# Histogram with ten key columns per step, and clearing only the parts of the edge table that the scatter can leave unwritten

A Trainium2 kernel in raw Bass, reviewed for correctness before it was run.

## The reference

~~~python
import numpy as np
import jax
import jax.numpy as jnp
def _softmax(x, axis=-1):
    return jax.nn.softmax(x, axis=axis)
def _gelu(x):
    return jax.nn.gelu(x, approximate=True)
def _silu(x):
    return jax.nn.silu(x)
def _sigmoid(x):
    return jax.nn.sigmoid(x)
def _layernorm(x, axis=-1, eps=1e-05):
    m = jnp.mean(x, axis=axis, keepdims=True)
    v = jnp.var(x, axis=axis, keepdims=True)
    return (x - m) / jnp.sqrt(v + eps)
def _scatter_add(tgt, idx, src, axis=0):
    return tgt.at[idx].add(src)
def _segment_sum(src, seg, n):
    return jax.ops.segment_sum(src, seg, n)
kernel_name = 'mk_gnn_resnorm_d2_gnn_r8_ecbd0f'
def setup_inputs(seed: int=0):
    np.random.seed(seed)
    _w = jnp.asarray
    def _rec_inputs():
        import jax
        import jax.numpy as jnp
        _gk = jax.random.key(seed)
        x = -0.000202 + 1 * jax.random.normal(jax.random.fold_in(_gk, 1), (12500, 64), jnp.float32)
        src = jax.random.randint(jax.random.fold_in(_gk, 2), (200000,), 0, 12500, jnp.int32)
        dst = jax.random.randint(jax.random.fold_in(_gk, 3), (200000,), 0, 12500, jnp.int32)
        _o = jnp.argsort(dst, stable=True)
        src = src[_o]
        dst = dst[_o]
        edge_attr_64 = 3.07312e-05 + 1.00008 * jax.random.normal(jax.random.fold_in(_gk, 11), (200000, 64), jnp.float32)
        edge_attr_64_n2 = 3.07312e-05 + 1.00008 * jax.random.normal(jax.random.fold_in(_gk, 12), (200000, 64), jnp.float32)
        edge_attr_64_n3 = 3.07312e-05 + 1.00008 * jax.random.normal(jax.random.fold_in(_gk, 13), (200000, 64), jnp.float32)
        return (x, src, dst, edge_attr_64, edge_attr_64_n2, edge_attr_64_n3)
    x, src, dst, edge_attr_64, edge_attr_64_n2, edge_attr_64_n3 = _rec_inputs()
    def _L0_gnn_setup():
        import jax, jax.numpy as jnp
        import numpy as np
        N = 12500
        E = 150000
        IN = 64
        H = 64
        OUT = 64
        def _demo_layer(h, src, dst, deg_pos, inv_deg, Wg, Wl, Ws, b):
            g = h @ Wg
            neigh_mean = jax.ops.segment_sum(h[dst], src, num_segments=h.shape[0]) * inv_deg[:, None]
            extra = neigh_mean @ Wl + h @ Ws
            out = g + deg_pos[:, None] * extra + b
            return jax.nn.elu(out)
        key = jax.random.key(seed)
        ks = jax.random.split(key, 12)
        x = jax.random.normal(ks[0], (N, IN), dtype=jnp.float32)
        edge_index = jax.random.randint(ks[1], (2, E), 0, N)
        def w(k, i, o):
            return jax.random.normal(k, (i, o), dtype=jnp.float32) * (1.0 / np.sqrt(i))
        return {'x': x, 'edge_index': edge_index, 'Wg1': w(ks[2], IN, H), 'Wl1': w(ks[3], IN, H), 'Ws1': w(ks[4], IN, H), 'b1': jnp.zeros((H,), jnp.float32), 'Wg2': w(ks[5], H, H), 'Wl2': w(ks[6], H, H), 'Ws2': w(ks[7], H, H), 'b2': jnp.zeros((H,), jnp.float32), 'Wgo': w(ks[8], H, OUT), 'Wlo': w(ks[9], H, OUT), 'Wso': w(ks[10], H, OUT), 'bo': jnp.zeros((OUT,), jnp.float32)}
    _L0_gnn_all = _L0_gnn_setup()
    _L0_gnn_in = {k: v for k, v in _L0_gnn_all.items() if k in ('Wg1', 'Wl1', 'Ws1', 'b1', 'Wg2', 'Wl2', 'Ws2', 'b2', 'Wgo', 'Wlo', 'Wso', 'bo')}
    del _L0_gnn_all
    def _L1_gnn_setup():
        import jax, jax.numpy as jnp
        import numpy as np
        N_NODES = 12500
        N_EDGES = 62500
        D_NODE = 64
        D_EDGE = 64
        D_TIME = 64
        D_OUT = 64
        key = jax.random.key(seed)
        ks = jax.random.split(key, 10)
        key_dim = D_NODE + D_TIME + D_EDGE
        m2_dim = D_NODE + D_TIME + D_OUT
        return {'node_feature': jax.random.normal(ks[0], (N_NODES, D_NODE), jnp.float32), 'edge_index': jax.random.randint(ks[1], (N_EDGES, 2), 0, N_NODES, jnp.int64), 'edge_feature': jax.random.normal(ks[2], (N_EDGES, D_EDGE), jnp.float32), 'src_time_features': jax.random.normal(ks[3], (N_EDGES, D_TIME), jnp.float32), 'edge_time': jax.random.normal(ks[4], (N_EDGES, D_TIME), jnp.float32), 'W1': jax.random.normal(ks[5], (D_OUT, key_dim), jnp.float32) / np.sqrt(key_dim), 'b1': jnp.zeros((D_OUT,), jnp.float32), 'W2': jax.random.normal(ks[6], (D_OUT, m2_dim), jnp.float32) / np.sqrt(m2_dim), 'b2': jnp.zeros((D_OUT,), jnp.float32)}
    _L1_gnn_all = _L1_gnn_setup()
    _L1_gnn_in = {k: v for k, v in _L1_gnn_all.items() if k in ('W1', 'b1', 'W2', 'b2')}
    del _L1_gnn_all
    return {'x': x, 'src': src, 'dst': dst, 'edge_attr_64': edge_attr_64, 'edge_attr_64_n2': edge_attr_64_n2, 'edge_attr_64_n3': edge_attr_64_n3, 'L0_gnn_Wg1': _L0_gnn_in['Wg1'], 'L0_gnn_Wl1': _L0_gnn_in['Wl1'], 'L0_gnn_Ws1': _L0_gnn_in['Ws1'], 'L0_gnn_b1': _L0_gnn_in['b1'], 'L0_gnn_Wg2': _L0_gnn_in['Wg2'], 'L0_gnn_Wl2': _L0_gnn_in['Wl2'], 'L0_gnn_Ws2': _L0_gnn_in['Ws2'], 'L0_gnn_b2': _L0_gnn_in['b2'], 'L0_gnn_Wgo': _L0_gnn_in['Wgo'], 'L0_gnn_Wlo': _L0_gnn_in['Wlo'], 'L0_gnn_Wso': _L0_gnn_in['Wso'], 'L0_gnn_bo': _L0_gnn_in['bo'], 'L1_gnn_W1': _L1_gnn_in['W1'], 'L1_gnn_b1': _L1_gnn_in['b1'], 'L1_gnn_W2': _L1_gnn_in['W2'], 'L1_gnn_b2': _L1_gnn_in['b2']}
def reference(x, src, dst, edge_attr_64, edge_attr_64_n2, edge_attr_64_n3, L0_gnn_Wg1, L0_gnn_Wl1, L0_gnn_Ws1, L0_gnn_b1, L0_gnn_Wg2, L0_gnn_Wl2, L0_gnn_Ws2, L0_gnn_b2, L0_gnn_Wgo, L0_gnn_Wlo, L0_gnn_Wso, L0_gnn_bo, L1_gnn_W1, L1_gnn_b1, L1_gnn_W2, L1_gnn_b2):
    import jax
    import jax.numpy as jnp
    def _L0_gnn_ref(x, edge_index, Wg1, Wl1, Ws1, b1, Wg2, Wl2, Ws2, b2, Wgo, Wlo, Wso, bo):
        import jax, jax.numpy as jnp
        import numpy as np
        N = 12500
        E = 150000
        IN = 64
        H = 64
        OUT = 64
        def _demo_layer(h, src, dst, deg_pos, inv_deg, Wg, Wl, Ws, b):
            g = h @ Wg
            neigh_mean = jax.ops.segment_sum(h[dst], src, num_segments=h.shape[0]) * inv_deg[:, None]
            extra = neigh_mean @ Wl + h @ Ws
            out = g + deg_pos[:, None] * extra + b
            return jax.nn.elu(out)
        src, dst = (edge_index[0], edge_index[1])
        n = x.shape[0]
        deg = jax.ops.segment_sum(jnp.ones(src.shape[0], x.dtype), src, num_segments=n)
        deg_pos = jnp.where(deg > 0, jnp.float32(1.0), jnp.float32(0.0))
        inv_deg = deg_pos / jnp.maximum(deg, 1.0)
        h = _demo_layer(x, src, dst, deg_pos, inv_deg, Wg1, Wl1, Ws1, b1)
        h = _demo_layer(h, src, dst, deg_pos, inv_deg, Wg2, Wl2, Ws2, b2)
        return _demo_layer(h, src, dst, deg_pos, inv_deg, Wgo, Wlo, Wso, bo)
    def _L1_gnn_ref(node_feature, edge_index, edge_feature, src_time_features, edge_time, W1, b1, W2, b2):
        import jax, jax.numpy as jnp
        import numpy as np
        N_NODES = 12500
        N_EDGES = 62500
        D_NODE = 64
        D_EDGE = 64
        D_TIME = 64
        D_OUT = 64
        N = node_feature.shape[0]
        ei = jnp.concatenate([edge_index, edge_index[:, ::-1]], axis=0)
        ef = jnp.concatenate([edge_feature, edge_feature], axis=0)
        stf = jnp.concatenate([src_time_features, src_time_features], axis=0)
        et = jnp.concatenate([edge_time, edge_time], axis=0)
        time_unit = src_time_features[0:1]
        node_id = jnp.arange(N, dtype=ei.dtype)
        ei = jnp.concatenate([ei, jnp.stack([node_id, node_id], axis=1)], axis=0)
        ef = jnp.concatenate([ef, jnp.zeros((N, ef.shape[1]), ef.dtype)], axis=0)
        stf = jnp.concatenate([stf, jnp.tile(time_unit, (N, 1))], axis=0)
        et = jnp.concatenate([et, jnp.tile(time_unit, (N, 1))], axis=0)
        node_i = ei[:, 0]
        node_j = ei[:, 1]
        src_vec = jnp.concatenate([node_feature[node_i], stf], axis=1)
        seg_sum = jax.ops.segment_sum(src_vec, node_i, num_segments=N)
        cnt = jax.ops.segment_sum(jnp.ones((node_i.shape[0], 1), src_vec.dtype), node_i, num_segments=N)
        source_node_vec = seg_sum / jnp.maximum(cnt, 1.0)
        target_vec = jnp.concatenate([node_feature[node_j], ef, et], axis=1)
        neighbor_emb = target_vec @ W1.T + b1
        neighbors_sum = jax.nn.relu(jax.ops.segment_sum(neighbor_emb, node_i, num_segments=N))
        out = jnp.concatenate([neighbors_sum, source_node_vec], axis=1) @ W2.T + b2
        return out
    edge_index = jnp.stack([src, dst])
    edge_index_t = jnp.stack([src, dst], axis=1)
    x = _layernorm(x + _L0_gnn_ref(x, edge_index, L0_gnn_Wg1, L0_gnn_Wl1, L0_gnn_Ws1, L0_gnn_b1, L0_gnn_Wg2, L0_gnn_Wl2, L0_gnn_Ws2, L0_gnn_b2, L0_gnn_Wgo, L0_gnn_Wlo, L0_gnn_Wso, L0_gnn_bo), axis=-1)
    x = _layernorm(x + _L1_gnn_ref(x, edge_index_t, edge_attr_64, edge_attr_64_n2, edge_attr_64_n3, L1_gnn_W1, L1_gnn_b1, L1_gnn_W2, L1_gnn_b2), axis=-1)
    return x
_drawn_inputs = setup_inputs
def setup_inputs(seed=0):
    import zlib
    import numpy as np
    out = dict(_drawn_inputs(seed))
    spreads = {'L0_gnn_b1': (0.0, 0.1),
     'L0_gnn_b2': (0.0, 0.1),
     'L0_gnn_bo': (0.0, 0.1),
     'L1_gnn_b1': (0.0, 0.1),
     'L1_gnn_b2': (0.0, 0.29)}
    factors = {}
    for name, (base, spread) in spreads.items():
        noise = np.random.default_rng([zlib.crc32(name.encode()), seed]).standard_normal(out[name].shape)
        drawn = base * np.exp(spread * noise) if base else spread * noise
        out[name] = jnp.asarray(drawn.astype(out[name].dtype))
    for name, factor in factors.items():
        out[name] = (out[name] * factor).astype(out[name].dtype)
    return out
~~~

## The kernel before

This version passed the check below.

Parts that the change does not touch are left out, as marked.

~~~python
from contextlib import ExitStack
import numpy as np
import concourse.bass as bass
from concourse import mybir
ALU = mybir.AluOpType
ACT = mybir.ActivationFunctionType
AX = mybir.AxisListType
F32 = mybir.dt.float32
BF16 = mybir.dt.bfloat16
FP8 = mybir.dt.float8e4
I32 = mybir.dt.int32
P = 128
D = 64
N = 12500
E = 200000
T = -(-N // P)
N_FULL = N // P
N_LAST = N - N_FULL * P
EPS = 1e-5
K = 4
CHUNKS_MAX = (E + (K - 1) * T * T) // K
NB = 32 * -(-((CHUNKS_MAX + T * (P - 1)) // P) // 32)
MV = 8
NG = NB // MV
NQ = NB // 4
TURN = 16
NI = NB // TURN
ZERO = NB * P
SL = K * P
BIG = 1.0e6
COLS = E // P
REST = E - COLS * P
LANES = 5
STEPS = -(-(COLS + 1) // LANES)
KEYG = -(-(COLS + 1) // P)
KEYC = KEYG * P
PB = 11
PBATCHES = COLS // PB
EF, ET, STF, ONE, LS, LD, ROW = 0, D, 2 * D, 3 * D, 3 * D + 1, 3 * D + 2, 3 * D + 4
FEAT = ONE + 1
HW = 3 * D
GW = K * HW
KW = HW + 1
G1W = K * KW + K
A0 = HW // 2
DEG = A0 + D
F0 = DEG + 1
NW = F0 + FEAT
CLEAR = 16
NT = 7
NGROUPS = T // NT
assert STEPS % 6 == 1 and PBATCHES % 3 == 1 and COLS % PB == 0 and NB % (2 * TURN) == 0 and T % NT == 0
assert NB % CLEAR == 0 and STEPS * LANES <= KEYC
def build(nc, x, src, dst, ef, stf, et, Wg1, Wl1, Ws1, b1, Wg2, Wl2, Ws2, b2, Wgo, Wlo, Wso, bo,
          W1t, c1, W2t, c2, out):
    with ExitStack() as ctx:
        early = ExitStack()
        middle = ExitStack()
        def sb(name, shape, dt=F32):
            return ctx.enter_context(nc.sbuf_tensor(name, shape, dt))
        def sb_early(name, shape, dt=F32):
            return early.enter_context(nc.sbuf_tensor(name, shape, dt))
        def sb_middle(name, shape, dt=F32):
            return middle.enter_context(nc.sbuf_tensor(name, shape, dt))
        def sem(name):
            return ctx.enter_context(nc.semaphore(name))
        table = nc.dram_tensor("by_src", ((NB + 1) * SL, ROW), F32).ap()
        table_chunks = table.rearrange("(c k) w -> c (k w)", k=K)
        gb = nc.dram_tensor("gathered", (P * (NB + 1), GW), BF16).ap()
        gb_v = gb.rearrange("(p b) w -> p (b w)", p=P)
        gb1 = nc.dram_tensor("gathered1", (P * (NB + 1), G1W), BF16).ap()
        gb1_v = gb1.rearrange("(p b) w -> p (b w)", p=P)
        oht_d = {k: nc.dram_tensor(f"oht{k}", (P, NB * SL // 2), BF16).ap() for k in (1, 2)}
        tidrow = nc.dram_tensor("tidrow", (KEYC // LANES + 1, LANES * P), BF16).ap()
        ps = ctx.enter_context(nc.psum_tensor("ps", [P, 8, 512], F32))
# ... lines 76 to 89 left out
        bias_n2 = sb("bias_n2", [P, D])
        unit = sb("unit", [P, D])
        inv = sb("inv", [P, T])
        linked = sb("linked", [P, T])
        hring = sb("hring", [P, 8, HW], BF16)
        gidx = sb("gidx", [P, 4, 4], I32)
        iota_row_i = sb_early("iota_row_i", [P, NB], I32)
        iota_part_i = sb_early("iota_part_i", [P, 1], I32)
        iota_row = sb_early("iota_row", [P, P])
        iota_blk = sb_early("iota_blk", [P, NB])
        iota_slot = sb_early("iota_slot", [P, NB])
        bin_lane = sb_early("bin_lane", [P, T, LANES], BF16)
        upper = sb_early("upper", [P, P])
        upper_bf = sb_early("upper_bf", [P, P], BF16)
        keys_i = {k: sb_early(f"keys_i{k}", [P, KEYG, P], I32) for k in "sd"}
        keys_f = sb_early("keys_f", [P, KEYG, P])
        tids = sb_early("tids", [P, KEYG, P], BF16)
        cols_i = sb_early("cols_i", [P, KEYC], I32)
        bits = sb_early("bits", [P, KEYC], I32)
        tid_f = sb_early("tid_f", [P, KEYC])
        tid = {k: sb_early(f"tid_{k}", [P, KEYC], BF16) for k in "sd"}
        meta = sb_early("meta", [P, KEYC, 4])
        pos = sb_early("pos", [P, KEYC], I32)
        prow = sb_early("prow", [P, 3, PB, ROW])
        ppos = sb_early("ppos", [P, 3, PB], I32)
        zeros = sb_early("zeros", [P, K * ROW])
        ohi = sb_early("ohi", [P, 3, T, LANES], BF16)
        ohj = sb_early("ohj", [P, 3, T, LANES], BF16)
        bc = sb_early("bc", [P, 3, LANES * P], BF16)
        oht_e = sb_early("oht_e", [P, 3, LANES * P])
        mask = sb_early("mask", [P, 3, LANES, P], BF16)
        snap = sb_early("snap", [P, 2, T])
        prod = sb_early("prod", [P, 2, LANES, T])
        cc_i = sb_early("cc_i", [P, T], I32)
        cc = {k: sb_early(f"cc{k}", [P, T]) for k in (1, 2)}
        excl = sb_early("excl", [P, T])
        base = {k: sb_early(f"base{k}", [P, T + 1]) for k in (1, 2)}
        base_t = {k: sb_early(f"base_t{k}", [P, T]) for k in (1, 2)}
        step_to = {k: sb_early(f"step_to{k}", [P, T + 1]) for k in (1, 2)}
        rinit = sb_early("rinit", [P, T])
        col = {k: sb_early(f"col{k}", [P, 8]) for k in (1, 2)}
        col_i = sb_early("col_i", [P, 2], I32)
        member = {k: sb_early(f"member{k}", [P, NB]) for k in (1, 2)}
        ended = sb_early("ended", [P, NB])
        thr = {k: sb_early(f"thr{k}", [P, NB]) for k in (1, 2)}
        steps = {k: sb_early(f"steps{k}", [P, NB]) for k in (1, 2)}
# ... lines 136 to 173 left out
            return flat[:, at:at + NT * w].rearrange("p (t k) -> p t k", k=w)
        cats = [in_tiles(flat, u * NT * P, P) for u in range(2)]
        catTs = [in_tiles(flat, (2 + u) * NT * P, P) for u in range(2)]
        nbs = [in_tiles(flat, 4 * NT * P + u * NT * D, D) for u in range(2)]
        hss = xress = [in_tiles(flat, 4 * NT * P + (2 + u) * NT * D, D) for u in range(2)]
        nas = [in_tiles(flat_o, u * NT * D, D) for u in range(2)]
        cats2 = [in_tiles(flat_h, 0, P), in_tiles(loc[1][:, :].bitcast(F32), 0, P)]
        nms = [sb(f"nm{u}", [P, NT, 8]) for u in range(2)]
        s_iota = sem("s_iota")
        s_const = sem("s_const")
        s_zero = sem("s_zero")
        s_clear = sem("s_clear")
        s_pad = sem("s_pad")
        s_load = {k: sem(f"s_load_{k}") for k in "sd"}
        s_keyf = sem("s_keyf")
        s_keyt = sem("s_keyt")
        s_keyr = sem("s_keyr")
        s_tids = sem("s_tids")
        s_tidrow = sem("s_tidrow")
        s_meta = sem("s_meta")
        s_v = sem("s_v")
        s_hoh = sem("s_hoh")
        s_hmm = sem("s_hmm")
        s_prep_v = sem("s_prep_v")
        s_prep_t = sem("s_prep_t")
# ... lines 199 to 217 left out
        vcount = [0]
        def chain(dve, ins):
            vcount[0] += 1
            ins.then_inc(s_v, 1)
            dve.wait_ge(s_v, vcount[0])
        class Wide:
# ... lines 224 to 303 left out
        TAIL_PB = PBATCHES // 3
# ... lines 305 to 315 left out
        ps_o = [ps[:, 4 + 2 * u:6 + 2 * u, :].rearrange("p a (t k) -> p (a t) k", k=P) for u in range(2)]
        def eight(ap):
            return ap.bitcast(FP8)
        def high(ap):
            return ap.bitcast(BF16)
        @block.sync
        def _(sp):
            sp.wait_ge(s_pad, 2)
            for k, a in (("s", src), ("d", dst)):
# ... lines 325 to 328 left out
                sp.dma_start(keys_i[k][0:rest, KEYG - 1, :],
                             a[whole:P * COLS].rearrange("(q p) -> q p", p=P)).then_inc(s_load[k], 16)
                sp.dma_start(keys_i[k][rest:rest + 1, KEYG - 1, 0:REST],
                             a[P * COLS:E].rearrange("(q p) -> q p", q=1)).then_inc(s_load[k], 16)
            sp.wait_ge(s_zero, 1)
            sp.dma_start(gb_v[:, NB * GW:(NB + 1) * GW], zeros[:, :].bitcast(BF16)[:, 0:GW]).then_inc(s_clear, 16)
            sp.dma_start(gb1_v[:, NB * G1W:(NB + 1) * G1W], zeros[:, :].bitcast(BF16)[:, 0:G1W]).then_inc(s_clear, 16)
            clears = table_chunks.rearrange("(b p) w -> p b w", p=P)
            sp.dma_start(clears[:, NB, :], zeros[:, :]).then_inc(s_clear, 16)
            sp.wait_ge(s_tids, 1)
            sp.dma_start(tidrow.rearrange("r c -> (r c)")[0:KEYC * P].rearrange("(g q p) -> q g p", q=P, p=P),
                         tids[:, :, :]).then_inc(s_tidrow, 16)
            for j in range(NB // CLEAR):
                sp.dma_start(clears[:, j * CLEAR:(j + 1) * CLEAR, :],
                             zeros[:, :].unsqueeze(1).to_broadcast([P, CLEAR, K * ROW])).then_inc(s_clear, 16)
            def load(s, use, first=False):
                if not first:
                    sp.wait_ge(s_pout[s], use * (PB * 16))
                sp.nop(nofuse=True)
                cols = bass.ds((3 * use + s) * PB, PB)
                for f, c in ((ef, EF), (et, ET), (stf, STF)):
                    v = f[0:P * COLS].rearrange("(c p) d -> p c d", p=P)
                    sp.dma_start(prow[:, s, :, c:c + D], v[:, cols, :]).then_inc(s_plod[s], 16)
                sp.dma_start(prow[:, s, :, ONE:ROW], meta[:, cols, :]).then_inc(s_plod[s], 16)
            def places(s, use):
                sp.dma_start(ppos[:, s, :], pos[:, bass.ds((3 * use + s) * PB, PB)]).then_inc(s_plod[s], 16)
            AHEAD = -(-3 * PB // LANES)
            sp.wait_ge(s_meta, 1)
# ... lines 357 to 361 left out
            with sp.Fori(1, STEPS // AHEAD) as i:
                for s in range(3):
# ... lines 364 to 367 left out
                    places(s, i)
            sp.wait_ge(s_pos, STEPS)
            with sp.Fori(STEPS // AHEAD, TAIL_PB) as i:
                for s in range(3):
# ... lines 372 to 374 left out
            places(0, TAIL_PB)
            sp.wait_ge(s_pout[1], TAIL_PB * (PB * 16))
            for f, c in ((ef, EF), (et, ET), (stf, STF)):
                sp.dma_start(prow[0:REST, 1, 0, c:c + D], f[P * COLS:E, :]).then_inc(s_prest, 16)
            sp.dma_start(prow[0:REST, 1, 0, ONE:ROW], meta[0:REST, COLS, :]).then_inc(s_prest, 16)
            sp.dma_start(ppos[0:REST, 1, 0:1], pos[0:REST, COLS:COLS + 1]).then_inc(s_prest, 16)
            sp.wait_ge(s_hpad, 1)
            sp.dma_start(acc[:, 0:N_FULL, :], x[0:N_FULL * P].rearrange("(t p) d -> p t d", p=P)).then_inc(s_xload, 16)
            sp.dma_start(acc[0:N_LAST, N_FULL, :], x[N_FULL * P:N, :]).then_inc(s_xload, 16)
            def blocks(ap, first, count, w):
                return ap[:, bass.ds(first * w, count * w)]
            def together(ap):
                return ap.rearrange("p b w -> p (b w)")
            def wide_by_dst(q):
# ... lines 389 to 410 left out
            def spread(q, node):
                def fetch(j, g):
                    sp.dma_start(together(oht_g[:, 4 * g:4 * g + 4, :]), blocks(oht_d[q.k], 4 * j, 4, SL // 2)).then_inc(
                        q.load[g], 16)
                def body(i, last):
                    for g in range(4):
                        j = 4 * i + g
# ... lines 418 to 437 left out
            def features(q):
                def fetch(f, u):
                    sp.dma_start(frows[:, u, :, :].rearrange("p k w -> p (k w)"), clears[:, f, :]).then_inc(feat_row[u], 16)
                def body(i, last):
                    for g in range(4):
                        f = 4 * i + (q.f0 + g)
# ... lines 444 to 462 left out
            with sp.Fori(1, NGROUPS // 2 - 1) as half:
                for u in range(2):
                    sp.wait_ge(node3.done, 2 * half + (u - 1))
                    sp.nop(nofuse=True)
                    sp.dma_start(xress[u], xs[:, bass.ds(2 * half * NT + u * NT, NT), :]).then_inc(s_xres[u], 16)
            sp.wait_ge(node3.done, NGROUPS - 3)
            sp.dma_start(xress[0], xs[:, (NGROUPS - 2) * NT:(NGROUPS - 1) * NT, :]).then_inc(s_xres[0], 16)
# ... lines 470 to 478 left out
            with sp.Fori(0, NGROUPS // 2 - 1) as half:
                for u in range(2):
                    sp.wait_ge(node4.done, 2 * half + (u + 1))
                    sp.nop(nofuse=True)
                    sp.dma_start(full[:, bass.ds((2 * half + u) * NT, NT), :], facc[:, bass.ds((2 * half + u) * NT, NT), 0:D]).then_inc(node4.out[u], 16)
            sp.wait_ge(node4.done, NGROUPS - 1)
            sp.dma_start(full[:, (NGROUPS - 2) * NT:(NGROUPS - 1) * NT, :], facc[:, (NGROUPS - 2) * NT:(NGROUPS - 1) * NT, 0:D]).then_inc(node4.out[0], 16)
# ... lines 486 to 489 left out
            sp.wait_ge(node4.out[1], (NGROUPS // 2 + 1) * 16)
        @block.gpsimd
        def _(pool):
            pool.iota(iota_row_i[:, :], [[1, NB]], base=0, channel_multiplier=0).then_inc(s_iota, 1)
            pool.iota(iota_part_i[:, :], [[0, 1]], base=0, channel_multiplier=1).then_inc(s_iota, 1)
            def scatter(s, use):
                pool.wait_ge(s_plod[s], use * 80 + 80)
                pool.nop(nofuse=True)
                for j in range(PB):
                    pool.indirect_dma_start(
                        out=table, out_offset=bass.IndirectOffsetOnAxis(ap=ppos[:, s, j:j + 1], axis=0),
                        in_=prow[:, s, j, :], in_offset=None).then_inc(s_pout[s], 16)
            pool.wait_ge(s_clear, 16 * (3 + NB // CLEAR))
            for s in range(3):
                scatter(s, 0)
            with pool.Fori(1, TAIL_PB) as i:
                for s in range(3):
                    scatter(s, i)
            scatter(0, TAIL_PB)
            pool.wait_ge(s_prest, 80)
            pool.nop(nofuse=True)
            pool.indirect_dma_start(
                out=table, out_offset=bass.IndirectOffsetOnAxis(ap=ppos[0:REST, 1, 0:1], axis=0),
                in_=prow[0:REST, 1, 0, :], in_offset=None).then_inc(s_prout, 16)
            def offsets(g, c):
                return bass.IndirectOffsetOnAxis(ap=gidx[:, g, c:c + 1], axis=0)
            def wide_by_dst(q):
                pool.wait_ge(s_hpad, 1)
                def body(i, first):
                    for c in range(TURN):
# ... lines 520 to 527 left out
                        pool.indirect_dma_start(
                            out=rows[:, c % 8, :, :].rearrange("p k w -> p (k w)"), out_offset=None,
                            in_=table_chunks, in_offset=offsets(g, c % 4)).then_inc(q.row[c], 16)
                loop(pool, body)
            def wide_by_src(q):
# ... lines 533 to 537 left out
                def body(i, first):
                    for c in range(TURN):
# ... lines 540 to 546 left out
                        pool.indirect_dma_start(out=ring1[:, c, :], out_offset=None, in_=gb1,
                                                in_offset=offsets(g, c % 4)).then_inc(q.got[g], 16)
                loop(pool, body)
            def gather(q, spread):
                for g in range(4):
                    pool.wait_ge(spread.out[g], 16 * (spread.o0 + NI))
                def body(i, first):
                    for c in range(TURN):
# ... lines 555 to 560 left out
                        pool.indirect_dma_start(out=ring[:, c, :], out_offset=None, in_=gb,
                                                in_offset=offsets(g, c % 4)).then_inc(q.got[g], 16)
                loop(pool, body)
            wide_by_dst(wide_d)
# ... lines 565 to 568 left out
            gather(sum5, spread5)
        @block.tensor
        def _(pe):
            flat = ps[:, :, :].rearrange("p b c -> p (b c)")
            pe.wait_ge(s_const, 1)
            for n in range(2):
                pe.wait_ge(s_keyf, n + 1)
                for g in range(KEYG):
                    mm = pe.transpose(flat[:, n * 2048 + g * P:n * 2048 + (g + 1) * P], keys_f[:, g, :], ident[:, :])
                mm.then_inc(s_keyt, 1)
            def histogram(j, u, first=False):
                pe.wait_ge(s_hoh, j + 1)
                for l in range(LANES):
                    mm = pe.matmul(ps[0:T, 0, 0:T], ohi[:, u, :, l], ohj[:, u, :, l], start=first and l == 0,
                                   stop=False, skip_group_check=True)
                mm.then_inc(s_hmm, 1)
            for u in range(2):
                histogram(u, u, u == 0)
            with pe.Fori(1, STEPS // 2) as m:
                for u in range(2):
                    histogram(2 * m + u, u)
            histogram(STEPS - 1, 0)
            pe.wait_ge(s_prep_v, 1)
            pe.transpose(ps[0:T, 1, 0:T], cc[1][0:T, :], ident[0:T, 0:T]).then_inc(s_prep_t, 1)
            pe.wait_ge(s_prep_v, 2)
            for k in (1, 2):
                mm = pe.matmul(ps[0:T, 1 + k, 0:1], upper[0:T, 0:T], col[k][0:T, 1:2], start=True, stop=True)
            mm.then_inc(s_prep_t, 1)
            pe.wait_ge(s_prep_v, 3)
            for k in (1, 2):
                mm = pe.transpose(ps[0:T, 3 + k, 0:T], base[k][0:T, 0:T], ident[0:T, 0:T])
            mm.then_inc(s_prep_t, 1)
            pe.wait_ge(s_prep_v, 4)
            pe.matmul(ps[0:T, 0, 0:T], ident[0:T, 0:T], rinit[0:T, :], start=True, stop=False,
                      skip_group_check=True).then_inc(s_upd, 1)
            HB = NB // 2
            for k in (1, 2):
                if k == 2:
                    pe.wait_ge(s_prep_v, 5)
                for a in range(2):
                    cut = slice(a * HB, (a + 1) * HB)
                    pe.matmul(ps[0:T + 1, 2 + a, 0:HB], base[k][0:T, :], member[k][0:T, cut], start=True, stop=True)
# ... lines 611 to 741 left out
            def layer(q):
# ... lines 743 to 761 left out
                product(NGROUPS - 1, 1)
            def last(q):
                def first_products(i, u):
                    pe.wait_ge(q.cat, i + 1)
# ... lines 766 to 832 left out
        def _(act):
# ... lines 834 to 843 left out
            act.dma_start(bias_n1[:, :], c1.unsqueeze(0).to_broadcast([P, D])).then_inc(s_wload, 16)
            act.dma_start(bias_n2[:, :], c2.unsqueeze(0).to_broadcast([P, D])).then_inc(s_wload, 16)
            act.dma_start(unit[:, :], stf[0:1, :].to_broadcast([P, D])).then_inc(s_wload, 16)
            def tile_ids(n, u):
                act.dma_start(bc[:, u, :], tidrow[bass.ds(n, 1), :].to_broadcast([P, LANES * P])).then_inc(s_bc[u], 16)
            act.wait_ge(s_tidrow, 16)
            for u in range(3):
                tile_ids(u, u)
            def rank(n, u, first, last=False):
                for l in range(LANES):
                    g = n * LANES + l
                    act.wait_ge(s_upd, g + 1)
                    if not first or u * LANES + l > 1:
                        act.wait_ge(s_look, g - 1)
                    act.copy(snap[0:T, (u * LANES + l) % 2, :], ps[0:T, 0, 0:T]).then_inc(s_snap, 1)
                if not last:
                    act.wait_ge(s_roh, n + 1)
# ... lines 861 to 869 left out
            def indices(q, j, g):
                rows_of = move[2] if q is wide_d else gb_row[q.k]
                act.copy(gidx[:, g, :], rows_of[:, bass.ds(4 * j, 4)]).then_inc(q.idx, 1)
            def wide_by_dst(q):
                def place(b, c):
                    act.wait_ge(q.row[c % TURN], b - c % TURN + 16)
                    act.copy(loc[2][:, bass.ds(b * K, K)], rows[:, c % 8, :, LD]).then_inc(q.loc, 1)
                def whole(b, c, first):
                    act.wait_ge(q.oh, b + 1)
# ... lines 879 to 881 left out
                def picked(b, c, first):
# ... lines 883 to 885 left out
                    act.copy(got_k[:, c % 8, 0:2, 0:HW], ps[:, 4 + 2 * (c % 2), 0:2 * HW].rearrange("p (k w) -> p k w", w=HW)
                             ).then_inc(q.g, 1)
                def body(i, first, last=False):
                    for c in range(TURN):
                        b, u = TURN * i + c, c % 2
# ... lines 891 to 917 left out
            def wide_by_src(q):
                def place(i, g):
                    act.wait_ge(q.got[g], 64 * i + (16 * NI + 64))
                    act.copy(loc[1][:, bass.ds(i * (TURN * K) + 4 * K * g, 4 * K)].rearrange("p (e k) -> p e k", k=K),
                             ring1[:, 4 * g:4 * g + 4, K * KW:G1W]).then_inc(q.loc, 1)
                def body(i, first, last=False):
                    for g in range(4):
                        if not (last and g > 1):
# ... lines 926 to 962 left out
            def sums(q):
                def whole(f, u, first):
# ... lines 965 to 967 left out
                    act.copy(fohf[u], foh[u][:, :, :].rearrange("p n k -> p k n")).then_inc(feat_ohf, 1)
                def body(i, first, last=False):
                    for g in range(4):
                        if not last:
# ... lines 972 to 989 left out
            def layer(q):
# ... lines 991 to 1009 left out
                group(NGROUPS - 1, 1)
            def last(q):
                def beside_next(i, u):
                    transposed(q, 3 * i + 3, 0, 0)
# ... lines 1014 to 1046 left out
        def _(dve):
            dve.memset(zeros[:, :], 0.0).then_inc(s_zero, 1)
            for k in "sd":
                dve.memset(keys_i[k][:, KEYG - 1, :], T * P).then_inc(s_pad, 1)
            for wmat in (*wts, w_n2):
                dve.memset(wmat[:, :], 0.0)
            dve.memset(meta[:, :, 0], 1.0)
            dve.memset(meta[:, :, 3], 0.0)
            for k in (1, 2):
                dve.memset(step_to[k][:, T:T + 1], BIG)
            dve.wait_ge(s_iota, 2)
            dve.tensor_copy(iota_part[:, :], iota_part_i[:, :])
            dve.tensor_copy(iota_blk[:, :], iota_row_i[:, :])
            chain(dve, dve.tensor_copy(iota_row[:, :], iota_row_i[:, 0:P]))
            dve.tensor_scalar(iota_slot[:, :], iota_blk[:, :], float(P), iota_part[:, 0:1], ALU.mult, ALU.add)
            dve.tensor_copy(bin_lane[:, :, :], iota_row_i[:, 0:T].unsqueeze(2).to_broadcast([P, T, LANES]))
            dve.tensor_scalar(iota_loc[:, :, :], iota_row[:, :].unsqueeze(2).to_broadcast([P, P, K]), 1.0, None, ALU.add)
            dve.tensor_scalar(ident[:, :], iota_row[:, :], iota_part[:, 0:1], None, ALU.is_equal)
            dve.tensor_scalar(ident_bf[:, :], iota_row[:, :], iota_part[:, 0:1], None, ALU.is_equal)
            dve.tensor_scalar(upper[:, :], iota_row[:, :], iota_part[:, 0:1], None, ALU.is_gt)
            dve.tensor_scalar(upper_bf[:, :], iota_row[:, :], iota_part[:, 0:1], None, ALU.is_gt).then_inc(s_const, 1)
            dve.wait_ge(s_const, 1)
            flat_keys = {k: keys_i[k][:, :, :].rearrange("p g c -> p (g c)") for k in "sd"}
            flat_f = keys_f[:, :, :].rearrange("p g c -> p (g c)")
            dve.wait_ge(s_load["s"], 48)
            dve.tensor_copy(flat_f, flat_keys["s"]).then_inc(s_keyf, 1)
            chain(dve, dve.tensor_scalar(bits[:, :], flat_keys["s"], 7, None, ALU.logical_shift_right))
            dve.tensor_copy(tids[:, :, :].rearrange("p g c -> p (g c)"), bits[:, :]).then_inc(s_tids, 1)
            dve.wait_ge(s_load["d"], 48)
# ... lines 1076 to 1083 left out
                chain(dve, dve.tensor_scalar(bits[:, :], cols_i[:, :], 7, None, ALU.logical_shift_right))
                if n == 0:
                    dve.tensor_copy(tid_f[:, :], bits[:, :])
                chain(dve, dve.tensor_copy(tid[k][:, :], bits[:, :]))
            dve.memset(cmp[:, 0, 0, 0:1], 0.0).then_inc(s_meta, 1)
            def bins_of(to, k, n):
                return dve.tensor_tensor(
                    to, tid[k][:, bass.ds(n * LANES, LANES)].unsqueeze(1).to_broadcast([P, T, LANES]),
                    bin_lane[:, :, :], ALU.is_equal)
            def histogram(n, u, first=False):
                if not first:
                    dve.wait_ge(s_hmm, n - 1)
                bins_of(ohi[:, u], "s", n)
                bins_of(ohj[:, u], "d", n).then_inc(s_hoh, 1)
            for u in range(2):
                histogram(u, u, True)
            with dve.Fori(1, STEPS // 2) as m:
                for u in range(2):
                    histogram(2 * m + u, u)
            histogram(STEPS - 1, 0)
            dve.wait_ge(s_hmm, STEPS)
            chain(dve, dve.tensor_scalar(cc_i[0:T, :], ps[0:T, 0, 0:T], float(K - 1), None, ALU.add))
            chain(dve, dve.tensor_scalar(cc_i[0:T, :], cc_i[0:T, :], K.bit_length() - 1, None, ALU.logical_shift_right))
            dve.tensor_copy(cc[1][0:T, :], cc_i[0:T, :]).then_inc(s_prep_v, 1)
            dve.wait_ge(s_prep_t, 1)
            chain(dve, dve.tensor_copy(cc[2][0:T, :], ps[0:T, 1, 0:T]))
            for k in (1, 2):
                at = col[k][0:T, :]
                chain(dve, dve.tensor_reduce(at[:, 0:1], cc[k][0:T, :], AX.X, ALU.add))
                chain(dve, dve.tensor_scalar(col_i[0:T, 0:1], at[:, 0:1], float(P - 1), None, ALU.add))
                chain(dve, dve.tensor_scalar(col_i[0:T, 1:2], col_i[0:T, 0:1], 7, None, ALU.logical_shift_right))
                chain(dve, dve.tensor_copy(at[:, 1:2], col_i[0:T, 1:2]))
            dve.memset(cmp[:, 0, 0, 0:1], 0.0).then_inc(s_prep_v, 1)
# ... lines 1117 to 1119 left out
                chain(dve, dve.tensor_copy(at[:, 2:3], ps[0:T, 1 + k, 0:1]))
                chain(dve, dve.tensor_scalar(at[:, 3:4], at[:, 2:3], float(P), None, ALU.mult))
                chain(dve, dve.tensor_scalar(at[:, 5:6], iota_part[0:T, :], float(T - 1), BIG, ALU.is_equal, ALU.mult))
                chain(dve, dve.tensor_tensor(at[:, 4:5], at[:, 2:3], at[:, 1:2], ALU.add))
                chain(dve, dve.tensor_tensor(at[:, 4:5], at[:, 4:5], at[:, 5:6], ALU.add))
                chain(dve, dve.tensor_tensor_scan(excl[0:T, :], cc[k][0:T, :], cc[k][0:T, :], 0.0, ALU.add, ALU.bypass))
                chain(dve, dve.tensor_tensor(excl[0:T, :], excl[0:T, :], cc[k][0:T, :], ALU.subtract))
                chain(dve, dve.tensor_scalar(base[k][0:T, 0:T], excl[0:T, :], at[:, 3:4], None, ALU.add))
                chain(dve, dve.tensor_tensor(base[k][0:T, T:T + 1], at[:, 3:4], at[:, 0:1], ALU.add))
                chain(dve, dve.tensor_scalar(ended[0:T, :], iota_blk[0:T, :], at[:, 4:5], None, ALU.is_ge))
                chain(dve, dve.tensor_scalar(member[k][0:T, :], iota_blk[0:T, :], at[:, 2:3], None, ALU.is_ge))
                chain(dve, dve.tensor_tensor(member[k][0:T, :], member[k][0:T, :], ended[0:T, :], ALU.subtract))
            dve.memset(cmp[:, 0, 0, 0:1], 0.0).then_inc(s_prep_v, 1)
            dve.wait_ge(s_prep_t, 3)
            for k in (1, 2):
                chain(dve, dve.tensor_tensor(excl[0:T, :], ps[0:T, 6 - k, 0:T], base[k][0:T, 0:T], ALU.subtract))
                chain(dve, dve.tensor_copy(step_to[k][0:T, 0:1], excl[0:T, 0:1]))
                chain(dve, dve.tensor_tensor(step_to[k][0:T, 1:T], excl[0:T, 1:T], excl[0:T, 0:T - 1], ALU.subtract))
            dve.tensor_scalar(rinit[0:T, :], base[1][0:T, 0:T], float(K), None, ALU.mult).then_inc(s_prep_v, 1)
            HB = NB // 2
            for k in (1, 2):
                dve.wait_ge(s_prep_t, 3 + k)
                for a in range(2):
                    cut = slice(a * HB, (a + 1) * HB)
                    chain(dve, dve.tensor_scalar(thr[k][0:T + 1, cut], iota_blk[0:T + 1, cut], -float(P), None, ALU.mult))
                    chain(dve, dve.tensor_tensor(thr[k][0:T + 1, cut], thr[k][0:T + 1, cut], ps[0:T + 1, 2 + a, 0:HB],
                                                 ALU.add))
# ... lines 1147 to 1150 left out
            def select(n, u):
                v, u = u % 3, u % 2
                dve.wait_ge(s_t, n + 1)
                dve.tensor_tensor(prod[:, u], ps[:, 1 + v, 0:LANES * T].rearrange("p (l b) -> p l b", b=T),
                                  ohj[:, v].rearrange("p b l -> p l b"), ALU.mult).then_inc(s_sel, 1)
                dve.wait_ge(s_sel, n + 1)
                with nc.allow_low_precision(reason="one whole number below 2**24 in a row of zeros"):
                    dve.tensor_reduce(pos[:, bass.ds(n * LANES, LANES)], prod[:, u], AX.X, ALU.add).then_inc(s_pos, 1)
            def rank(m, u, first):
                n, v = 6 * m + u, u % 3
# ... lines 1161 to 1167 left out
                for l in range(LANES):
                    ins = dve.scalar_tensor_tensor(mask[:, u, l, :], bc[:, u, l * P:(l + 1) * P],
                                                   tid_f[:, bass.ds(n * LANES + l, 1)], upper_bf[:, :],
                                                   ALU.is_equal, ALU.mult)
                ins.then_inc(s_roh, 1)
            for u in range(6):
                rank(0, u, u < 3)
# ... lines 1175 to 1208 left out
            for s in range(3):
                dve.wait_ge(s_pout[s], (TAIL_PB + (1 if s == 0 else 0)) * (PB * 16))
            dve.wait_ge(s_prout, 16)
            dve.memset(acc[:, N_FULL, :], 0.0).then_inc(s_hpad, 1)
# ... lines 1213 to 1220 left out
            dve.wait_ge(s_ready, 1)
            def one_hots(to, k, b):
                return dve.tensor_tensor(to, loc[k][:, bass.ds(b * K, K)].unsqueeze(1).to_broadcast([P, P, K]),
                                         iota_loc[:, :, :], ALU.is_equal)
            def four_of(bank):
                return ps[:, bank:bank + 2, :].rearrange("p b (h c) -> p (b h) c", c=256)
            def four_one_hots(to, k, m):
                places = loc[k][:, bass.ds(m * (4 * K), 4 * K)].rearrange("p (e k) -> p e k", k=K)
                return dve.tensor_tensor(to, places.unsqueeze(2).to_broadcast([P, 4, P, K]),
# ... lines 1230 to 1233 left out
            def wide_by_dst(q):
# ... lines 1235 to 1237 left out
                def picked(b, c, first):
# ... lines 1239 to 1242 left out
                    dve.tensor_copy(got_k[:, c % 8, 2:4, 0:HW], ps[:, 5 + 2 * (c % 2), 0:2 * HW].rearrange("p (k w) -> p k w", w=HW)
                                    ).then_inc(q.gv, 1)
                def body(i, first, last=False):
                    for half in range(2):
                        at = tiles(2, TURN * i + 8 * half, 8, mybir.EngineType.DVE)
                        for e in range(8):
                            c = 8 * half + e
                            b = TURN * i + c
                            dve.tensor_scalar(hring[:, e, :], parts_at(at[e]), 1.0, None, ALU.mult).then_inc(q.hc, 1)
                            if not (last and c > TURN - 3):
                                ones(b + 2, c + 2)
# ... lines 1254 to 1258 left out
                            to = node_at(at[e], F0, FEAT)
                            dve.tensor_tensor(to, to, ps[:, c % 2, 0:FEAT], ALU.add).then_inc(q.add, 1)
                for b in range(2):
                    ones(b, b)
# ... lines 1263 to 1268 left out
            def wide_by_src(q):
                def ones(m, u):
                    dve.wait_ge(q.loc, m + 1)
                    four_one_hots(oh_w[u], 1, m).then_inc(q.oh, 1)
                def body(i, first, last=False):
                    for g in range(4):
                        m, u = 4 * i + g, g % 2
# ... lines 1276 to 1285 left out
                        for e in range(4):
                            if not first or g + e > 0:
                                dve.wait_ge(q.add, 4 * m + e)
                            to = node_at(at[4 * u + e], A0, D + 1)
                            dve.tensor_tensor(to, to, red[:, u, e], ALU.add).then_inc(q.add, 1)
                for m in range(2):
                    ones(m, m)
# ... lines 1293 to 1306 left out
            def sums(q):
# ... lines 1308 to 1313 left out
                def features(f, u, at, first):
# ... lines 1315 to 1317 left out
                    to = node_at(at, F0, FEAT)
                    dve.tensor_tensor(to, to, ps[:, 4 + u, 0:FEAT], ALU.add).then_inc(feat_add, 1)
                def body(i, first, last=False):
                    at_f = tiles(1, q.f0 if first else 4 * i + (q.f0 - 1), 4, mybir.EngineType.DVE)
                    for g in range(4):
# ... lines 1323 to 1332 left out
                        for e in range(4):
# ... lines 1334 to 1336 left out
                            to = node_at(at[4 * u + e], A0, D)
                            dve.tensor_tensor(to, to, red[:, u, e, 0:D], ALU.add).then_inc(q.add, 1)
                        if not first or g > 0:
                            features(f - 1, 1 - u, at_f[g - 1 if first else g], q.f0 == 0 and first and g == 1)
# ... lines 1341 to 1350 left out
                dve.wait_ge(feat_add, q.f0 + NQ)
            def spread_over(ap):
                return ap.unsqueeze(2).to_broadcast([P, NT, D])
            class Steps:
# ... lines 1355 to 1502 left out
_INS = ["x", "src", "dst", "edge_attr_64", "edge_attr_64_n2", "edge_attr_64_n3",
        "L0_gnn_Wg1", "L0_gnn_Wl1", "L0_gnn_Ws1", "L0_gnn_b1", "L0_gnn_Wg2", "L0_gnn_Wl2", "L0_gnn_Ws2", "L0_gnn_b2",
        "L0_gnn_Wgo", "L0_gnn_Wlo", "L0_gnn_Wso", "L0_gnn_bo", "L1_gnn_W1", "L1_gnn_b1", "L1_gnn_W2", "L1_gnn_b2"]
def kernel(**inputs):
# ... lines 1507 to 1510 left out
    for name in _INS:
# ... lines 1512 to 1516 left out
        args.append(nc.dram_tensor(f"in_{name}", a.shape, mybir.dt.from_np(a.dtype), kind="ExternalInput").ap())
    args.append(nc.dram_tensor("out_x", (N, D), F32, kind="ExternalOutput").ap())
# ... lines 1519 to 1522 left out
~~~

## The change

The change shortens the preparation phase. The (source tile, destination tile) histogram handles ten key columns per step instead of five, with its one-hots placed in the memory of `oht_e` and `prod`, which are idle at that time. The edge table is no longer zeroed whole: only blocks from `FILLED` on, the last chunk of every bin and the last block of every source tile are cleared, since the scatter overwrites every other row. The last chunks come from DVE arithmetic and are cleared by indirect DMAs on the Pool queue. The last blocks pass through a small matmul into a row that the SP engine reads into registers.

~~~diff
--- before.py
+++ after.py
@@ -31,8 +31,10 @@
 COLS = E // P
 REST = E - COLS * P
 LANES = 5
 STEPS = -(-(COLS + 1) // LANES)
+HLANES = 10
+HSTEPS = -(-(COLS + 1) // HLANES)
 KEYG = -(-(COLS + 1) // P)
 KEYC = KEYG * P
 PB = 11
 PBATCHES = COLS // PB
@@ -45,13 +47,14 @@
 A0 = HW // 2
 DEG = A0 + D
 F0 = DEG + 1
 NW = F0 + FEAT
-CLEAR = 16
+CLEAR = 14
+FILLED = E // K // P
 NT = 7
 NGROUPS = T // NT
-assert STEPS % 6 == 1 and PBATCHES % 3 == 1 and COLS % PB == 0 and NB % (2 * TURN) == 0 and T % NT == 0
-assert NB % CLEAR == 0 and STEPS * LANES <= KEYC
+assert HSTEPS % 2 == 1 and HSTEPS * HLANES <= KEYC and STEPS % 6 == 1 and PBATCHES % 3 == 1 and COLS % PB == 0 and NB % (2 * TURN) == 0 and T % NT == 0
+assert (NB - FILLED) % CLEAR == 0 and STEPS * LANES <= KEYC
 def build(nc, x, src, dst, ef, stf, et, Wg1, Wl1, Ws1, b1, Wg2, Wl2, Ws2, b2, Wgo, Wlo, Wso, bo,
           W1t, c1, W2t, c2, out):
     with ExitStack() as ctx:
         early = ExitStack()
@@ -98,8 +101,9 @@
         iota_row = sb_early("iota_row", [P, P])
         iota_blk = sb_early("iota_blk", [P, NB])
         iota_slot = sb_early("iota_slot", [P, NB])
         bin_lane = sb_early("bin_lane", [P, T, LANES], BF16)
+        bin_hlane = sb_early("bin_hlane", [P, T, HLANES], BF16)
         upper = sb_early("upper", [P, P])
         upper_bf = sb_early("upper_bf", [P, P], BF16)
         keys_i = {k: sb_early(f"keys_i{k}", [P, KEYG, P], I32) for k in "sd"}
         keys_f = sb_early("keys_f", [P, KEYG, P])
@@ -119,8 +123,13 @@
         oht_e = sb_early("oht_e", [P, 3, LANES * P])
         mask = sb_early("mask", [P, 3, LANES, P], BF16)
         snap = sb_early("snap", [P, 2, T])
         prod = sb_early("prod", [P, 2, LANES, T])
+        hist_i, hist_j = (flat_of.bitcast(BF16)[:, 0:2 * T * HLANES].rearrange("p (u t l) -> p u t l", u=2, l=HLANES)
+                          for flat_of in (oht_e[:, :, :].rearrange("p v e -> p (v e)"),
+                                          prod[:, :, :, :].rearrange("p u l t -> p (u l t)")))
+        last_chunk = sb_early("last_chunk", [P, T], I32)
+        last_block = sb_early("last_block", [1, T], I32)
         cc_i = sb_early("cc_i", [P, T], I32)
         cc = {k: sb_early(f"cc{k}", [P, T]) for k in (1, 2)}
         excl = sb_early("excl", [P, T])
         base = {k: sb_early(f"base{k}", [P, T + 1]) for k in (1, 2)}
@@ -182,8 +191,9 @@
         s_iota = sem("s_iota")
         s_const = sem("s_const")
         s_zero = sem("s_zero")
         s_clear = sem("s_clear")
+        s_last = sem("s_last")
         s_pad = sem("s_pad")
         s_load = {k: sem(f"s_load_{k}") for k in "sd"}
         s_keyf = sem("s_keyf")
         s_keyt = sem("s_keyt")
@@ -337,11 +347,18 @@
             sp.dma_start(clears[:, NB, :], zeros[:, :]).then_inc(s_clear, 16)
             sp.wait_ge(s_tids, 1)
             sp.dma_start(tidrow.rearrange("r c -> (r c)")[0:KEYC * P].rearrange("(g q p) -> q g p", q=P, p=P),
                          tids[:, :, :]).then_inc(s_tidrow, 16)
-            for j in range(NB // CLEAR):
-                sp.dma_start(clears[:, j * CLEAR:(j + 1) * CLEAR, :],
+            for j in range(FILLED, NB, CLEAR):
+                sp.dma_start(clears[:, j:j + CLEAR, :],
                              zeros[:, :].unsqueeze(1).to_broadcast([P, CLEAR, K * ROW])).then_inc(s_clear, 16)
+            sp.wait_ge(s_last, 2)
+            for n in range(0, T, 7):
+                _, last = nc.values_load_multi_w_load_instructions(
+                    last_block[0:1, n:n + 7], engines=[mybir.EngineType.SP], min_val=0, max_val=NB - 1,
+                    skip_runtime_bounds_check_because="a tile's last block is below NB by construction")
+                for b in last:
+                    sp.dma_start(clears[:, bass.ds(b, 1), :], zeros[:, :].unsqueeze(1)).then_inc(s_clear, 16)
             def load(s, use, first=False):
                 if not first:
                     sp.wait_ge(s_pout[s], use * (PB * 16))
                 sp.nop(nofuse=True)
@@ -498,9 +515,14 @@
                 for j in range(PB):
                     pool.indirect_dma_start(
                         out=table, out_offset=bass.IndirectOffsetOnAxis(ap=ppos[:, s, j:j + 1], axis=0),
                         in_=prow[:, s, j, :], in_offset=None).then_inc(s_pout[s], 16)
-            pool.wait_ge(s_clear, 16 * (3 + NB // CLEAR))
+            pool.wait_ge(s_last, 1)
+            for j in range(T):
+                pool.indirect_dma_start(
+                    out=table_chunks, out_offset=bass.IndirectOffsetOnAxis(ap=last_chunk[0:T, j:j + 1], axis=0),
+                    in_=zeros[0:T, :], in_offset=None).then_inc(s_clear, 16)
+            pool.wait_ge(s_clear, 16 * (3 + (NB - FILLED) // CLEAR + 2 * T))
             for s in range(3):
                 scatter(s, 0)
             with pool.Fori(1, TAIL_PB) as i:
                 for s in range(3):
@@ -577,25 +599,26 @@
                     mm = pe.transpose(flat[:, n * 2048 + g * P:n * 2048 + (g + 1) * P], keys_f[:, g, :], ident[:, :])
                 mm.then_inc(s_keyt, 1)
             def histogram(j, u, first=False):
                 pe.wait_ge(s_hoh, j + 1)
-                for l in range(LANES):
-                    mm = pe.matmul(ps[0:T, 0, 0:T], ohi[:, u, :, l], ohj[:, u, :, l], start=first and l == 0,
+                for l in range(HLANES):
+                    mm = pe.matmul(ps[0:T, 0, 0:T], hist_i[:, u, :, l], hist_j[:, u, :, l], start=first and l == 0,
                                    stop=False, skip_group_check=True)
                 mm.then_inc(s_hmm, 1)
             for u in range(2):
                 histogram(u, u, u == 0)
-            with pe.Fori(1, STEPS // 2) as m:
+            with pe.Fori(1, HSTEPS // 2) as m:
                 for u in range(2):
                     histogram(2 * m + u, u)
-            histogram(STEPS - 1, 0)
+            histogram(HSTEPS - 1, 0)
             pe.wait_ge(s_prep_v, 1)
             pe.transpose(ps[0:T, 1, 0:T], cc[1][0:T, :], ident[0:T, 0:T]).then_inc(s_prep_t, 1)
             pe.wait_ge(s_prep_v, 2)
             for k in (1, 2):
                 mm = pe.matmul(ps[0:T, 1 + k, 0:1], upper[0:T, 0:T], col[k][0:T, 1:2], start=True, stop=True)
             mm.then_inc(s_prep_t, 1)
             pe.wait_ge(s_prep_v, 3)
+            pe.matmul(ps[0:1, 6, 0:T], col[1][0:T, 6:7], ident[0:T, 0:T], start=True, stop=True)
             for k in (1, 2):
                 mm = pe.transpose(ps[0:T, 3 + k, 0:T], base[k][0:T, 0:T], ident[0:T, 0:T])
             mm.then_inc(s_prep_t, 1)
             pe.wait_ge(s_prep_v, 4)
@@ -1059,8 +1082,9 @@
             dve.tensor_copy(iota_blk[:, :], iota_row_i[:, :])
             chain(dve, dve.tensor_copy(iota_row[:, :], iota_row_i[:, 0:P]))
             dve.tensor_scalar(iota_slot[:, :], iota_blk[:, :], float(P), iota_part[:, 0:1], ALU.mult, ALU.add)
             dve.tensor_copy(bin_lane[:, :, :], iota_row_i[:, 0:T].unsqueeze(2).to_broadcast([P, T, LANES]))
+            dve.tensor_copy(bin_hlane[:, :, :], iota_row_i[:, 0:T].unsqueeze(2).to_broadcast([P, T, HLANES]))
             dve.tensor_scalar(iota_loc[:, :, :], iota_row[:, :].unsqueeze(2).to_broadcast([P, P, K]), 1.0, None, ALU.add)
             dve.tensor_scalar(ident[:, :], iota_row[:, :], iota_part[:, 0:1], None, ALU.is_equal)
             dve.tensor_scalar(ident_bf[:, :], iota_row[:, :], iota_part[:, 0:1], None, ALU.is_equal)
             dve.tensor_scalar(upper[:, :], iota_row[:, :], iota_part[:, 0:1], None, ALU.is_gt)
@@ -1092,17 +1116,20 @@
                     bin_lane[:, :, :], ALU.is_equal)
             def histogram(n, u, first=False):
                 if not first:
                     dve.wait_ge(s_hmm, n - 1)
-                bins_of(ohi[:, u], "s", n)
-                bins_of(ohj[:, u], "d", n).then_inc(s_hoh, 1)
+                for to, k in ((hist_i, "s"), (hist_j, "d")):
+                    ins = dve.tensor_tensor(
+                        to[:, u], tid[k][:, bass.ds(n * HLANES, HLANES)].unsqueeze(1).to_broadcast([P, T, HLANES]),
+                        bin_hlane[:, :, :], ALU.is_equal)
+                ins.then_inc(s_hoh, 1)
             for u in range(2):
                 histogram(u, u, True)
-            with dve.Fori(1, STEPS // 2) as m:
+            with dve.Fori(1, HSTEPS // 2) as m:
                 for u in range(2):
                     histogram(2 * m + u, u)
-            histogram(STEPS - 1, 0)
-            dve.wait_ge(s_hmm, STEPS)
+            histogram(HSTEPS - 1, 0)
+            dve.wait_ge(s_hmm, HSTEPS)
             chain(dve, dve.tensor_scalar(cc_i[0:T, :], ps[0:T, 0, 0:T], float(K - 1), None, ALU.add))
             chain(dve, dve.tensor_scalar(cc_i[0:T, :], cc_i[0:T, :], K.bit_length() - 1, None, ALU.logical_shift_right))
             dve.tensor_copy(cc[1][0:T, :], cc_i[0:T, :]).then_inc(s_prep_v, 1)
             dve.wait_ge(s_prep_t, 1)
@@ -1128,10 +1155,19 @@
                 chain(dve, dve.tensor_tensor(base[k][0:T, T:T + 1], at[:, 3:4], at[:, 0:1], ALU.add))
                 chain(dve, dve.tensor_scalar(ended[0:T, :], iota_blk[0:T, :], at[:, 4:5], None, ALU.is_ge))
                 chain(dve, dve.tensor_scalar(member[k][0:T, :], iota_blk[0:T, :], at[:, 2:3], None, ALU.is_ge))
                 chain(dve, dve.tensor_tensor(member[k][0:T, :], member[k][0:T, :], ended[0:T, :], ALU.subtract))
+            at = col[1][0:T, :]
+            chain(dve, dve.tensor_tensor(at[:, 6:7], at[:, 2:3], at[:, 1:2], ALU.add))
+            chain(dve, dve.tensor_scalar(at[:, 6:7], at[:, 6:7], -1.0, 0.0, ALU.add, ALU.max))
             dve.memset(cmp[:, 0, 0, 0:1], 0.0).then_inc(s_prep_v, 1)
+            chain(dve, dve.tensor_scalar(ended[0:T, 0:T], cc[1][0:T, :], 0.0, BIG, ALU.is_equal, ALU.mult))
+            chain(dve, dve.tensor_tensor(excl[0:T, :], base[1][0:T, 0:T], cc[1][0:T, :], ALU.add))
+            chain(dve, dve.tensor_tensor(excl[0:T, :], excl[0:T, :], ended[0:T, 0:T], ALU.add))
+            dve.tensor_scalar(last_chunk[0:T, :], excl[0:T, :], -1.0, float(ZERO), ALU.add, ALU.min).then_inc(s_last, 1)
+            dve.wait_ge(s_last, 1)
             dve.wait_ge(s_prep_t, 3)
+            dve.tensor_copy(last_block[:, :], ps[0:1, 6, 0:T]).then_inc(s_last, 1)
             for k in (1, 2):
                 chain(dve, dve.tensor_tensor(excl[0:T, :], ps[0:T, 6 - k, 0:T], base[k][0:T, 0:T], ALU.subtract))
                 chain(dve, dve.tensor_copy(step_to[k][0:T, 0:1], excl[0:T, 0:1]))
                 chain(dve, dve.tensor_tensor(step_to[k][0:T, 1:T], excl[0:T, 1:T], excl[0:T, 0:T - 1], ALU.subtract))
~~~

## The check

The check is the build for the chip, then a run in the instruction-level simulator with its race detector on. The run must end, and the outputs must be finite and agree with the reference within bounds. The ways it can end:

A. it passes
B. a data race: two accesses to the same memory (SBUF, PSUM or DRAM) that nothing orders, a PSUM bank conflict among them
C. a semaphore race: a wait that different increments can meet, or an increment or clear that is not ordered with a wait and can change what the wait sees
D. deadlock or hang: instructions wait on each other for ever, whether the build finds the cycle, the simulator stops, or the run times out
E. NaN or inf turns up in an output or on the way
F. wrong values: finite, but they differ from the reference by more than the check allows
G. a read of memory that was never written or still holds another tile's data, or an access out of bounds
H. the build refuses the kernel: no space, an operand or instruction that the hardware rules do not allow, or a check of the builder such as low-precision accumulation
I. the chip stops the program with an error

## The review, before the run

**Constants.** T=98, NB=544, FILLED=390, KEYC=1664, HSTEPS=157. There are (544-390)/14 = 11 static clears. All asserts hold: 157 is odd, 1570 ≤ 1664 and 154 % 14 = 0.

**Histogram counts: safe.**
- The steps are 0 and 1, then m=1..77 giving 2..155, then 156 on buffer 0. Both engines agree.
- `dve.wait_ge(s_hmm, n - 1)` frees the buffer of step n-2. `dve.wait_ge(s_hmm, HSTEPS)` waits for all 157.
- Columns 1563..1569 hold the memset value `T * P`, which is tile 98 and matches no bin.

**Aliases: safe.**
- `hist_i` and `hist_j` need 1960 bf16 elements. `oht_e` has 3840 and `prod` exactly 1960.
- The rank and select code that uses those tensors comes on DVE after the `s_hmm` wait, so PE has finished reading.

**Last block: safe.**
- `at[:, 6:7]` is start + count - 1, chained before the third `s_prep_v`.
- PE writes bank 6 after that wait. The base transposes use banks 4 and 5.
- The later transpose increment covers the new matmul. DVE reads bank 6 after `s_prep_t` 3 and before it raises `s_prep_v` to 4.

**Last chunk: safe arithmetic.**
- `base + cc - 1`, with an empty bin sent to `ZERO` = 69632, stays inside 69760 chunk rows.
- `excl` is reused only after `dve.wait_ge(s_last, 1)`.

**Coverage: complete.**
- At least 50000 chunks exist, so at least 391 blocks are used, and every block from 390 on is cleared.
- Below that, a row is unwritten only in a bin's last chunk or a tile's last block.

**Semaphores.**
- `s_clear` receives 3 + 11 + 98 + 98 = 210 completions. Pool waits for `16 * (3 + 11 + 2 * T)` = 3360, the full total, before the first scatter.
- `s_last` is raised twice by DVE in order.
- SP blocks on `s_last` 2, but the path to it needs only earlier SP work, PE, DVE and Pool's two early iotas. No cycle appears.

**Write against write on `table`: doubtful.** Three groups of DMAs now clear this DRAM tensor, and only the final wait follows them.
- Static clears on SP: `clears[:, j:j + CLEAR, :]`, blocks 390..543.
- Dynamic clears on SP: `clears[:, bass.ds(b, 1), :]`, one per source tile.
- Indirect clears on Pool: `table_chunks` at `last_chunk[0:T, j:j + 1]`.

These footprints are not disjoint.
- A tile has about 2048 edges in 98 bins of about 21, so about 550 chunks, usually 5 blocks. The total is about 490 blocks.
- The last blocks of roughly the final 20 tiles therefore lie at or above 390, inside the static clears. SP issues both without waiting on `s_clear` between them.
- About 37 chunks of each tile fall in its last block, so the last chunks of some 6 bins, always including the tile's final bin, lie there. Pool and SP both write those bytes.
- Pool starts at `s_last` 1 and SP's dynamic clears at `s_last` 2. Neither waits for the other, and Pool does not wait for the static clears either.

The Trainium skill's DMA page says that two DMAs through the same engine or queue are not ordered and that only the completion semaphore orders them.

All writers store zeros, so the values come out right. A race detector that looks at addresses and order does not excuse equal data. The earlier kernel gives no precedent: its clears covered disjoint blocks, its scatters hit distinct rows, and one wait separated the two. A pass requires the detector to ignore such DRAM overlaps, or to treat one queue as ordered and skip indirect writes.

**Space.** About 2.7 KB is added to the early phase. The total cannot be confirmed because allocations are left out.

**Least trust:** the overlapping zero fills of `table` by SP and Pool.

Chances: A 0.36, B 0.48, C 0.03, D 0.03, E 0.01, F 0.02, G 0.02, H 0.04, I 0.01.

Forecast: B

## The result

The version failed with a data race.

~~~text
RaceCondition: Single-core race (core 0)
WRITE(by_src) without proper synchronization with prior op WRITE(by_src) that updates s_clear to 64, but this WRITE only waited on s_clear >= 0. Both are SDMA packets (numbered per (queue, engine) ring, over the whole run, in the order their producers registered them): prior is packets on HWDGE queue of SP (qSPDynamicHW) engines 0,1,2,3,4,5,6,7,8,9,10,11,12,13,14,15 (#10 on engine 0); current is packet #0 on SWDGE queue 0 (qPoolDynamic) engine 11: different DMA queues, and nothing but a waited semaphore orders packets across queues. Remedy: wait the earlier DMA's semaphore before issuing the l [cut]
Prior Instruction I-65 :  SP DMACopy out=[dt.float32@by_src_set+39137280:[[784, 128], [100352, 14], [1, 784]]] in=[dt.float32@zeros_set:[[784, 128], [0, 14], [1, 784]]] queue=qSPDynamicHW mode=Copy oob_is_err=True cce_op=AluOpType.bypass single_packet=False ant_dge_precooked=True  update:S[s_clear]+=16
Current Instruction I-1986 :  PL DMACopy out=[dt.float32@by_src_set:[[784, 69760], [1, 784]]] in=[dt.float32@zeros_set:[[784, 98], [1, 784]], dt.int32@last_chunk_set:[[98, 98], [1, 1]], R[Pool_last_index_1984]] queue=qPoolDynamic mode=Copy oob_is_err=True cce_op=AluOpType.bypass single_packet=False ant_dge_precooked=False  update:S[s_clear]+=16
~~~

## Why

**The fault.** In the earlier version every Pool write to `table` stood behind `pool.wait_ge(s_clear, 16 * (3 + NB // CLEAR))`. The change puts new Pool writes in front of that wait:

- `pool.wait_ge(s_last, 1)` is the only wait placed before them.
- `for j in range(T):` then issues indirect DMAs into `table_chunks`.
- `pool.wait_ge(s_clear, 16 * (3 + (NB - FILLED) // CLEAR + 2 * T))` comes only afterwards.

`s_last` is raised by DVE when `last_chunk` is ready. It says nothing about SP's clears, so at its first clear Pool has waited on no value of `s_clear`. That is the message's "only waited on s_clear >= 0".

**The prior write.** Its offset 39137280 is 390 × 100352, the start of block 390. It covers 14 blocks, so it is the trip j = 390 of `for j in range(FILLED, NB, CLEAR):`. Three DMAs raised `s_clear` before it (the `gb_v`, `gb1_v` and block `NB` clears). Its increment is therefore the fourth, 4 × 16 = 64, as printed.

**The current write.** The operand `last_chunk_set:[[98, 98], [1, 1]]` carries no offset, so it is column 0, the trip j = 0. Column 0 holds the last chunk of each source tile's first bin, a few chunks into that tile's first block. A tile has about 547 chunks and so takes about 5 blocks. Tiles 78, 79 and 80 then start near blocks 390, 395 and 400, inside the 14 blocks SP is zeroing. Both queues write those rows, and no wait lies between them.

**What the detector compared.** SP's clear of block `NB` also writes `by_src` and is equally unwaited. The report names neither it nor the last static clear, but the one that column 0 plausibly reaches. This suggests that real row addresses were compared and not the whole-table pattern, but it is not proof.

**Smallest repair (no repair shown, not run).**

- On SP, before the loop over `last_block`: wait for `s_clear` ≥ 16 × (3 + 11) = 224.

Up to 1792 only SP raises the semaphore, and each threshold is the full total issued so far, so no part of a later DMA can fill the count. The Pool wait removes the reported pair and also the pair formed with SP's clears of last blocks. The SP wait orders the two SP groups against each other.

This gives real order and does not only silence the check. No cycle arises: SP's clears need DVE and PE through `s_last`, and of Pool only the early iotas. The price is that Pool's clears start later.

A Pool wait for 224 in place of 1792, with the SP wait kept, would remove the reported pair. It would leave Pool against SP's last-block clears, which can share chunks. Without the SP wait, partial completions of those last-block clears could fill the count of 224 before the static clears have landed.

**Not involved.** The wider histogram, the aliases `hist_i` and `hist_j`, the bank 6 matmul and the final wait of 3360 play no part in the message.

**Not settled.** The run stopped at the first race. Whether the other overlapping pairs would be reported, SP against SP on one queue above all, is not shown. Nor is it shown whether the rest of the change gives right values.

## On a chip

By the code the overlap would not change the values: every overlapping clear copies from `zeros`, and the later wait for 16 × 210 = 3360 on `s_clear` holds the scatter until all clears have landed. The lack of order is real on the chip too, since the Trainium skill's DMA page says only a waited completion semaphore orders DMAs; no chip run is shown.

## The review in hindsight

The forecast was right. The deciding step was to treat the three groups of clears as writers of one DRAM tensor, to see that "These footprints are not disjoint", and to look for a wait on `s_clear` in front of each. The sentence "Pool does not wait for the static clears either" names the reported pair. The review also refused to let equal data excuse the overlap, and it showed why the earlier kernel gave no precedent.

One small gap: its numbers for Pool's rows cover the chunks in each tile's last block, which is the pair with SP's last-block clears. The overlap with the static clears, the pair reported, was stated without rows. Column 0 of `last_chunk` gives them: each tile's first bin ends in the tile's first block, which for tiles from about 78 on lies at block 390 or above.

## What to carry to other kernels

When one wide clear is split into several smaller ones on different queues, list the address range of each piece and look for overlap between the pieces, not only between clear and use. A final wait for the total orders the later readers and writers but not the pieces among themselves. Writing equal values does not excuse an unordered overlap in the race detector. When new DMAs are put in front of an existing wait, ask which earlier writes that wait was holding off.
